# A change to a kernel

A Trainium2 kernel in raw Bass. Each change is traced through the code before it is run; then its result is given, and at the end why.

## The inputs

From the reference program:

~~~python
kernel_name = 'mk_conv_seq_d2_conv_nhwc64_0f0246'
~~~

The reference program's inputs, by name, type and shape:

~~~text
x: float32 [8, 256, 256, 64]
L0_conv_qkv_w: float32 [192, 64]
L0_conv_qkv_b: float32 [192]
L0_conv_proj_w: float32 [64, 64]
L0_conv_proj_b: float32 [64]
L0_conv_logit_scale: float32 [4, 1, 1]
L0_conv_cpb_w1: float32 [512, 2]
L0_conv_cpb_b1: float32 [512]
L0_conv_cpb_w2: float32 [4, 512]
L0_conv_norm1_g: float32 [64]
L0_conv_norm1_b: float32 [64]
L0_conv_norm2_g: float32 [64]
L0_conv_norm2_b: float32 [64]
L0_conv_fc1_w: float32 [256, 64]
L0_conv_fc1_b: float32 [256]
L0_conv_fc2_w: float32 [64, 256]
L0_conv_fc2_b: float32 [64]
L1_conv_w_real: float32 [64, 128, 128]
L1_conv_w_imag: float32 [64, 128, 128]
~~~

## The kernel

This version passes the check below. Parts that the changes do not touch are left out, as marked.

~~~python
from collections import namedtuple
from contextlib import ExitStack
import numpy as np
import concourse.bass as bass
from concourse import mybir
F32 = mybir.dt.float32
ALU = mybir.AluOpType
ACT = mybir.ActivationFunctionType
AX = mybir.AxisListType
P = 128
C = 64
HEADS, HD = 4, 16
WIN = 4
N = WIN * WIN
HID = 256
ROWS = 16
QW = 32
GPS = 4
SLOTS = 8
LAG = 10
PEEL = 16
RELS = (2 * WIN - 1) ** 2
KERNEL = 25
MODES = 128
T = 256
LNUP = 2.0 ** 16
EXP_SET = "natural_log_exp_and_others"
GELU_SET = "gelu_and_others"
# ... lines 29 to 62 left out
def swin_then_fourier(nc, x, qkv_wt, qkv_b, v_b, proj_wt, proj_b, logit_scale, cpb_w1t, cpb_b1, cpb_w2t,
                      n1g, n1b, n2g, n2b, fc1_wt, fc1_b, fc2_wt, fc2_b, w_real, w_imag,
                      coords, pick, parity, mean, dft, inverse, average, out, y, mix):
    B, H, W, _ = x.shape
    NS = B * H // ROWS
    G = NS * GPS
    BL1, NCH = out.shape[0], C
    HALF = W // 2
    xr = x.rearrange("b h w c -> (b h) w c")
    yr = y.rearrange("b h c w -> (b h) c w")
    with ExitStack() as ctx:
        def sb(name, cols):
            return ctx.enter_context(nc.sbuf_tensor(name, [P, cols], F32))
        def sem(name):
            return ctx.enter_context(nc.semaphore(name))
        ps = ctx.enter_context(nc.psum_tensor("ps", [P, 8, 512], F32))
        arena = sb("arena", 2 * T * C)
        used = [0]
        def carve(cols):
            a = used[0]
            used[0] += cols
            assert used[0] <= 2 * T * C
            return arena[:, a:a + cols]
# ... lines 86 to 88 left out
        b1 = carve(2)
# ... lines 90 to 114 left out
        sq = carve(1024)
        ss, ssc, lss = carve(C), [carve(C) for _ in range(2)], carve(C)
        rn = [carve(C).rearrange("p (w s h) -> p w s h", w=2, s=SLOTS) for _ in range(2)]
        kn = carve(512)
        qe = carve(1024)
        kT = carve(512)
        qT = carve(1024).rearrange("p (s q n) -> p s q n", s=SLOTS, q=2)
        prob = [carve(512) for _ in range(2)]
        mx, sm, rs = (carve(4 * SLOTS) for _ in range(3))
        pT = carve(512)
        vexp = carve(1024).rearrange("p (s h e d) -> p s h e d", s=SLOTS, h=HEADS, e=2)
        oT = [carve(512) for _ in range(2)]
        sq1, sq1x, sq2, yg = (carve(512) for _ in range(4))
        x1T, x1r = [carve(512) for _ in range(2)], [carve(512) for _ in range(4)]
        l12, r12 = (carve(1024).rearrange("p (k n) -> p k n", k=2) for _ in range(2))
        ystripe = [sb(f"ystripe{i}", ROWS * HALF)[:, :].rearrange("p (r n) -> p r n", r=ROWS)
                   for i in range(2)]
        NB = 8
        dftm, invm, avgm = sb("dftm", 1024), sb("invm", 512), sb("avgm", 512)
        wri = [sb(f"wri{i}", 2 * P) for i in range(2)]
        vri = [sb(f"vri{i}", 512) for i in range(2)]
        mats = sb("mats", NB * 512)
        amat = [mats[:, i * 512:(i + 1) * 512] for i in range(NB)]
        hT = [mats[:, i * 1024:(i + 1) * 1024].rearrange("p (a n) -> p a n", a=2) for i in (1, 2)]
        rows = sb("rows", NB * 512)
        xch = [rows[:, i * 512:(i + 1) * 512] for i in range(NB)]
        kTx = rows[:, 0:2048].rearrange("p (c s q t) -> p c s q t", c=4, s=SLOTS, q=2)
        pTx = rows[:, 2048:4096].rearrange("p (c q x h n) -> p c q x h n", c=4, q=2, x=SLOTS, h=2)
        kTb = rows[:, 0:2048].rearrange("p (c n) -> p c n", c=4)
        pTb = rows[:, 2048:4096].rearrange("p (c n) -> p c n", c=4)
        orow = arena[:, :].rearrange("p (k n c) -> p k n c", k=2, c=C)
        mmb = [ps[:, 4, :], ps[:, 5, :]]
        acc, tr = ps[:, 6, :], ps[:, 7, :]
        MA, MB = ps[:, 0:2, :], ps[:, 2:4, :]
        SB, PV = ps[:, 4, :], ps[:, 5, :]
        D1, H2 = ps[:, 6, :], ps[:, 7, :]
        VV = ps[:, 4:6, :]
        V1, V2 = VV[:, 0, :], VV[:, 1, :]
        XT = PV
        consts, made, set_up = sem("consts"), sem("made"), sem("set_up")
        made_id, wts = sem("made_id"), sem("wts")
        x_in, y_out = [sem("x_in0"), sem("x_in1")], [sem(f"y_out{i}") for i in range(4)]
        xT_ps, qk_ps, v_ps2, S_ps, pv_ps, proj_ps = (
            sem(n + "_ps") for n in ("xT", "qk", "vproj", "S", "pv", "proj"))
        x1r_in = [sem(f"x1r_in{i}") for i in range(4)]
        xr_in, kTx_in, pTx_in, xTc_sb = sem("xr_in"), sem("kTx_in"), sem("pTx_in"), sem("xTc_sb")
        var_ps, fc1a_ps, fc1b_ps, fc2a_ps, fc2b_ps = (
            sem(n + "_ps") for n in ("var", "fc1a", "fc1b", "fc2a", "fc2b"))
        sq1x_in = sem("sq1x_in")
        xT_sb, squared, logged, rooted, exped, oT_sb = (
            sem(n) for n in ("xT_sb", "squared", "logged", "rooted", "exped", "oT_sb"))
        sq1_sb, sq2_sb, l12_sb, r12_sb = (
            sem(n + "_sb") for n in ("sq1", "sq2", "l12", "r12"))
        gelu0, gelu1 = sem("gelu0"), sem("gelu1")
        qk_sb, vb_sb, summed, clamped, kT_sb, qT_sb = (
            sem(n) for n in ("qk_sb", "vb_sb", "summed", "clamped", "kT_sb", "qT_sb"))
        biased, maxed, prob_sum, prob_rec, pT_sb = (
            sem(n) for n in ("biased", "maxed", "prob_sum", "prob_rec", "pT_sb"))
        dn1_sb, x1_sb, dn2_sb = sem("dn1_sb"), sem("x1_sb"), sem("dn2_sb")
        v0_sb, v1_sb, scaled, kn_sb, qe_sb = (
            sem(n) for n in ("v0_sb", "v1_sb", "scaled", "kn_sb", "qe_sb"))
        shifted, probs, yg_sb, y_sb = (
            sem(n) for n in ("shifted", "probs", "yg_sb", "y_sb"))
        passed = sem("passed")
        w_in = [sem("w_in0"), sem("w_in1")]
        v_ps, v_sb, m_ps, m_sb = sem("v_ps"), sem("v_sb"), sem("m_ps"), sem("m_sb")
        m_out = [sem(f"m_out{i}") for i in range(NB)]
        ch_in = [sem(f"ch_in{i}") for i in range(NB)]
        o_ps, o_act, o_dve, rows_out = sem("o_ps"), sem("o_act"), sem("o_dve"), sem("rows_out")
        def there(g):
            return not isinstance(g.base, int) or 0 <= g.base + g.off < G
        def need(eng, s, g, per=1):
            if there(g):
                assert isinstance(g.base, int) or PEEL + g.off >= 0
                eng.wait_ge(s, g.base * per + (g.off + 1) * per)
        def need_norms(eng, s, g, h):
            if there(g) or there(h):
                eng.wait_ge(s, h.base + (h.off + 3))
        def after(eng, *users):
            for s, g in users:
                if there(g):
                    need(eng, s, g)
                    return
        def settled(eng):
            eng.sem_inc(passed, 1)
        def before(g, n=1):
            return Group(g.base, g.off - n)
        def need_slot(eng, s, g, n, loads=1):
            if there(g):
                r, per = ring(g, n), 16 * loads // n
                eng.wait_ge(s[r], g.base * per + (g.off - r + n) * per)
        def ring(g, n):
            return (g.off + (g.base if isinstance(g.base, int) else 0)) % n
        def over_groups(eng, step, unroll):
            for i in range(PEEL):
                step(i, 0)
            with eng.Fori(PEEL, G, unroll) as s:
                for k in range(unroll):
                    step(s, k)
            for i in range(G, G + LAG):
                step(i, 0)
        def ago(s, k):
            return [Group(s, k - d) for d in range(LAG + 2)]
# ... lines 218 to 220 left out
        def _(sp):
            n = [0]
            def const(dst, src):
                n[0] += 1
                sp.dma_start(dst, src).then_inc(consts, 16)
            sp.wait_ge(set_up, 5)
            for a in range(2):
                const(wqkv[a * C:a * C + C, :], qkv_wt)
# ... lines 229 to 253 left out
            assert 16 * n[0] == consts_in, n[0]
            def mix_loads(c2, j, first):
                if not first:
                    sp.wait_ge(v_ps, c2 * 2 + (j - 1))
                sp.dma_start(wri[j][:, 0:P], w_real[bass.ds(c2 * 2 + j, 1)].rearrange("a m k -> (a m) k")).then_inc(w_in[j], 16)
                sp.dma_start(wri[j][:, P:2 * P], w_imag[bass.ds(c2 * 2 + j, 1)].rearrange("a m k -> (a m) k")).then_inc(w_in[j], 16)
            def mix_store(c2, j):
                sp.wait_ge(m_sb, c2 * 2 + j + 1)
                sp.dma_start(mix[bass.ds(c2 * 2 + j, 1)].rearrange("a p n -> (a p) n"), amat[j]).then_inc(m_out[j], 16)
            mix_loads(0, 0, True)
            mix_loads(0, 1, True)
# ... lines 265 to 271 left out
            def load_x(s, q, g):
                if there(g):
                    need(sp, xT_ps, before(g, 2))
                    for a in range(2):
                        src = xr[bass.ds(s * ROWS + q * WIN, WIN)][:, a * HALF:(a + 1) * HALF, :]
                        sp.dma_start(xin[ring(g, 2)][:, :, a * C:a * C + C], src.rearrange("r p c -> p r c")).then_inc(x_in[ring(g, 2)], 16)
            def copy_x(g):
                if there(g):
                    need(sp, xT_sb, g)
                    sp.dma_start(xr8[ring(g, 8)], xT[ring(g, 2)]).then_inc(xr_in, 16)
            def copy_x1(g):
                if there(g):
                    need(sp, x1_sb, g)
                    sp.dma_start(x1r[ring(g, 4)], x1T[ring(g, 2)]).then_inc(x1r_in[ring(g, 4)], 16)
            def spread_p(g):
                if there(g):
                    need(sp, pT_sb, g)
                    for c in range(4):
                        r = slice(32 * c, 32 * c + 32)
                        sp.dma_start(pTb[r, c, :], pT[r, :]).then_inc(pTx_in, 16)
            def swap_halves(g):
                if there(g):
                    need(sp, sq1_sb, g)
                    for a in range(2):
                        sp.dma_start(sq1x[a * C:a * C + C, :], sq1[(1 - a) * C:(2 - a) * C, :]).then_inc(sq1x_in, 16)
            def spread_k(g):
                if there(g):
                    need(sp, kT_sb, g)
                    for c in range(4):
                        r = slice(32 * c, 32 * c + 32)
                        sp.dma_start(kTb[r, c, :], kT[r, :]).then_inc(kTx_in, 16)
            def store_y(s, h):
                need(sp, y_sb, h)
                u = ring(h, 8) // 2
                for a in range(2):
                    sp.dma_start(
                        yr[bass.ds(s * ROWS + u % 2 * 8, 8), :, a * HALF:(a + 1) * HALF].rearrange("r c n -> c r n"),
                        ystripe[u // 2][a * C:(a + 1) * C, u % 2 * 8:u % 2 * 8 + 8, :]).then_inc(y_out[u], 16)
            def turn(b, k):
                copy_x(Group(b, k - 1))
                copy_x1(Group(b, k - 8))
                swap_halves(Group(b, k - 7))
                spread_p(Group(b, k - 5))
                spread_k(Group(b, k - 3))
            for i in range(PEEL):
                load_x(i // GPS, i % GPS, Group(i, 0))
                turn(i, -1)
                if i % 2 == 0 and i >= 14:
                    store_y((i - 14) // GPS, Group(i - 13, 0))
            with sp.Fori(2, NS // 2) as d:
                for k in range(8):
                    load_x(d * 2 + k // GPS, k % GPS, Group(d * 8, k))
                    turn(d * 8, k - 1)
                    if k % 2 == 0:
                        store_y(d * 2 + (k - 14) // GPS, Group(d * 8, k - 13))
            for i in range(G, G + 14):
                turn(i, -1)
                if i % 2 == 0:
                    store_y((i - 14) // GPS, Group(i - 13, 0))
            for i in range(4):
                sp.wait_ge(y_out[i], 8 * NS)
            for j in range(2):
                sp.wait_ge(m_out[j], 16 * (NCH // 2))
            def channel_in(b, cq, j, before):
                if before is not None:
                    sp.wait_ge(o_ps, before)
                c = cq * NB + j
                sp.dma_start(amat[j], mix[bass.ds(c, 1)].rearrange("a p n -> (a p) n")).then_inc(ch_in[j], 16)
                sp.dma_start(xch[j].rearrange("p (k n) -> p k n", k=2),
                             y[b].rearrange("(k t) c n -> t k c n", k=2)[:, :, bass.ds(c, 1), :].rearrange("t k c n -> t k (c n)")).then_inc(ch_in[j], 16)
            for b in range(BL1):
                for j in range(NB):
                    channel_in(b, 0, j, b * NCH + j + 1 - NB if b else None)
                with sp.Fori(1, NCH // NB) as cq:
                    for j in range(NB):
                        channel_in(b, cq, j, cq * NB + (b * NCH + j + 1 - NB))
        @block.tensor
        def _(pe):
            mm = pe.matmul
            pe.wait_ge(consts, consts_in)
            for k in range(4):
                mm(acc[:, k * RELS:(k + 1) * RELS], cw1[0:2, k * P:(k + 1) * P], cco[0:2, :],
                   start=True, stop=True).then_inc(made, 1)
            pe.wait_ge(set_up, 6)
            for k in range(4):
                ins = mm(tr[0:RELS, 0:HEADS], hid[:, k, :], cw2[:, k, :], start=(k == 0), stop=(k == 3))
            ins.then_inc(made, 1)
            pe.wait_ge(set_up, 8)
            for m in range(N):
                ins = mm(acc[:, 0:N * HEADS].rearrange("p (m h) -> p m h", h=HEADS)[:, m, :], picks[0:RELS, m, :],
                         table[0:RELS, :], start=True, stop=True)
            ins.then_inc(made, 1)
            pe.wait_ge(wts, 8)
            mm(tr[:, 0:HEADS], wpb[0:C + 1, :], bv[0:C + 1, :], start=True, stop=True).then_inc(made, 1)
            pe.wait_ge(wts, 9)
            mm(tr[:, 0:HEADS], ones, b2, start=True, stop=True).then_inc(made, 1)
            pe.wait_ge(wts, 10)
            for k in range(2):
                ins = mm(tr[:, k * 4:k * 4 + 4], w1[0:C, k * P:(k + 1) * P], offs[0:C, :], start=True, stop=True)
            ins.then_inc(made, 1)
            def mix_step(c2, j, first):
                pe.wait_ge(w_in[j], c2 * 32 + 32)
                if not first:
                    pe.wait_ge(v_sb, c2 * 2 + (j - 1))
                mm(mmb[j], wri[j][:, 0:P], dftm[:, 0:512], start=True, stop=False)
                mm(mmb[j], wri[j][:, P:2 * P], dftm[:, 512:1024], start=False, stop=True).then_inc(v_ps, 1)
            def mix_step2(c2, j, first):
                pe.wait_ge(v_sb, c2 * 2 + j + 1)
                if not first:
                    pe.wait_ge(m_sb, c2 * 2 + (j - 1))
                for k in range(2):
                    for r in range(2):
                        ins = mm(ps[:, j, k * T:(k + 1) * T], vri[j][:, r * T + k * P:r * T + (k + 1) * P],
                                 invm[:, r * T:(r + 1) * T], start=(r == 0), stop=(r == 1))
                ins.then_inc(m_ps, 1)
# ... lines 387 to 390 left out
            with pe.Fori(1, NCH // 2) as c2:
                for j in range(2):
                    mix_step(c2, j, False)
                for j in range(2):
                    mix_step2(c2, j, False)
            pe.wait_ge(m_sb, NCH)
            pe.wait_ge(set_up, 15)
            pe.wait_ge(wts, 12)
            pe.wait_ge(made_id, 4)
            def step(s, k):
                i0, i1, i2, i3, i4, i5, i6, i7, i8, i9, i10, i11 = ago(s, k)
                def turn_x(g):
                    if there(g):
                        need_slot(pe, x_in, g, 2, 2)
                        after(pe, (oT_sb, i6), (xT_sb, before(g)))
                        for p in range(4):
                            ins = pe.transpose(XT.rearrange("p (x r j e) -> p r x e j", x=N, r=4, e=2)[:, p],
                                               xin[ring(g, 2)][:, p, :], ident)
                        ins.then_inc(xT_ps, 1)
# ... lines 410 to 418 left out
                def project_v(g):
                    if there(g):
                        need(pe, xTc_sb, g)
                        after(pe, (gelu1, i9), (vb_sb, before(g)))
                        for c in range(4):
                            for a in range(2):
                                ins = mm(MB[:, a, c * C:(c + 1) * C],
                                         xTc[a * C:a * C + C, c * P:(c + 1) * P],
                                         wqkv[a * C:a * C + C, 2 * C:3 * C], start=True, stop=True, tile_position=(a * C, 0))
                        ins.then_inc(v_ps2, 1)
# ... lines 429 to 475 left out
                def variances(g, h):
                    if there(g) or there(h):
                        need(pe, sq1x_in, g, 32)
                        need(pe, sq2_sb, h)
                        need(pe, biased, i4)
                        after(pe, (xT_sb, i0), (oT_sb, i6))
                        if not (there(i4) and there(i6)) and (there(i8) or there(i10)):
                            need_norms(pe, l12_sb, i8, i10)
                        settled(pe)
                        if there(g):
                            for a in range(2):
                                b = 1 - a
                                ins = mm(V1[b * C:b * C + C, :], ones[a * C:a * C + C, a * C:a * C + C],
                                         sq1x[a * C:a * C + C, :], start=True, stop=True, tile_position=(a * C, b * C))
                        if there(h):
                            for a in range(2):
                                ins = mm(V2[a * C:a * C + C, :], ones[a * C:a * C + C, a * C:a * C + C],
                                         sq2[a * C:a * C + C, :], start=True, stop=True, tile_position=(a * C, a * C))
                        ins.then_inc(var_ps, 1)
                def first_layer(g, kk, M, done):
                    if there(g):
# ... lines 497 to 501 left out
                        for a in range(2):
                            ins = mm(M[:, a, :], w1[a * C:a * C + C, kk * P:(kk + 1) * P], x1T[ring(g, 2)][a * C:a * C + C, :],
                                     start=True, stop=True, tile_position=(a * C, 0))
                        ins.then_inc(done, 1)
                def second_layer(g, kk, done):
                    if there(g):
                        if kk == 0:
                            need(pe, gelu0, g)
                            need(pe, yg_sb, before(g))
                        else:
                            need(pe, gelu1, g)
                        for a in range(2):
                            ins = mm(H2[a * C:a * C + C, :], w2[:, kk, :], hT[kk][:, a, :],
                                     start=(kk == 0), stop=(kk == 1), tile_position=(0, a * C))
                        ins.then_inc(done, 1)
                first_layer(i9, 0, MA, fc1a_ps)
                first_layer(i9, 1, MB, fc1b_ps)
                weighted(i6)
                scores(i4)
                project(i7)
                turn_x(i0)
                second_layer(i9, 0, fc2a_ps)
                second_layer(i9, 1, fc2b_ps)
                project_qk(i1)
                project_v(i1)
                variances(i7, i9)
            over_groups(pe, step, 2)
            def channel(b, cq, j, first):
                pe.wait_ge(ch_in[j], cq * 32 + (b * (NCH // NB) + 1) * 32)
                if not first:
                    pe.wait_ge(o_dve if j % 2 else o_act, cq * (NB // 2) + (b * (NCH // 2) + j // 2 + 1 - NB // 2))
                for k in range(2):
                    for r in range(2):
                        ins = mm(ps[:, j, k * T:(k + 1) * T], amat[j][:, r * T + k * P:r * T + (k + 1) * P],
                                 xch[j][:, r * T:(r + 1) * T], start=(r == 0), stop=(r == 1))
                ins.then_inc(o_ps, 1)
            for b in range(BL1):
                for j in range(NB):
                    channel(b, 0, j, b == 0)
                with pe.Fori(1, NCH // NB) as cq:
                    for j in range(NB):
                        channel(b, cq, j, False)
        @block.scalar
        def _(act):
            f = act.activation
            act.wait_ge(consts, consts_in)
            act.wait_ge(set_up, 7)
            f(table[0:RELS, :], table[0:RELS, :], ACT.Sigmoid).then_inc(set_up, 1)
            act.wait_ge(set_up, 13)
            f(scale, scale, ACT.Exp).then_inc(set_up, 1)
            def mix_step(c2, j, first):
                act.wait_ge(v_ps, c2 * 2 + j + 1)
                if not first:
                    act.wait_ge(m_ps, c2 * 2 + (j - 1))
                f(vri[j][:, :], mmb[j], ACT.Copy).then_inc(v_sb, 1)
            for j in range(2):
                mix_step(0, j, True)
            with act.Fori(1, NCH // 2) as c2:
                for j in range(2):
                    mix_step(c2, j, False)
            def step(s, k):
                i0, i1, i2, i3, i4, i5, i6, i7, i8, i9, i10, i11 = ago(s, k)
                def keep_x(g):
                    if there(g):
                        need(act, xT_ps, g)
                        need(act, qk_ps, before(g, 2))
                        need(act, xr_in, before(g), 16)
                        need(act, xTc_sb, before(g, 2))
                        f(xT[ring(g, 2)], XT, ACT.Copy).then_inc(xT_sb, 1)
                def log_norm(g):
                    if there(g):
                        need(act, clamped, g)
                        f(lss, ssc[ring(g, 2)], ACT.Ln, scale=LNUP).then_inc(logged, 1)
                def root_norm(g):
                    if there(g):
                        need(act, logged, g)
                        need(act, qe_sb, before(g, 2))
                        need(act, kn_sb, before(g, 2))
                        f(rn[ring(g, 2)].rearrange("p w s h -> p (w s h)"), lss, ACT.Exp, scale=-0.5, bias=up)\
                            .then_inc(rooted, 1)
                def exponent(g):
                    if there(g):
                        need(act, shifted, g)
                        f(prob[ring(g, 2)], prob[ring(g, 2)], ACT.Exp).then_inc(exped, 1)
                def keep_o(g):
                    if there(g):
                        need(act, pv_ps, g)
                        need(act, proj_ps, before(g, 2))
                        f(oT[ring(g, 2)], PV, ACT.Copy).then_inc(oT_sb, 1)
                def square1(g):
                    if there(g):
                        need(act, proj_ps, g)
                        need(act, sq1x_in, before(g), 32)
                        f(sq1, D1, ACT.Square, bias=be1).then_inc(sq1_sb, 1)
                def square2(g):
                    if there(g):
                        need(act, fc2b_ps, g)
                        need_norms(act, var_ps, i8, i10)
                        f(sq2, H2, ACT.Square, bias=be2).then_inc(sq2_sb, 1)
                def log_norms(g, h):
                    if there(g) or there(h):
                        need_norms(act, var_ps, g, h)
                        k = slice(0 if there(g) else 1, 2 if there(h) else 1)
                        f(l12[:, k, :], VV[:, k, :], ACT.Ln, bias=eps).then_inc(l12_sb, 1)
                def root_norms(g, h):
                    if there(g) or there(h):
                        need_norms(act, l12_sb, g, h)
                        need(act, dn1_sb, before(g))
                        need(act, dn2_sb, before(h))
                        k = slice(0 if there(g) else 1, 2 if there(h) else 1)
                        f(r12[:, k, :], l12[:, k, :], ACT.Exp, scale=-0.5).then_inc(r12_sb, 1)
                def gelu(g, kk, M, ready, free, done):
                    if there(g):
                        need(act, ready, g)
                        need(act, free, before(g))
                        f(hT[kk], M, ACT.Gelu, bias=b1[:, kk:kk + 1]).then_inc(done, 1)
                keep_o(i6)
                gelu(i9, 0, MA, fc1a_ps, fc2a_ps, gelu0)
                gelu(i9, 1, MB, fc1b_ps, fc2b_ps, gelu1)
                square1(i7)
                keep_x(i0)
                act.preload_act_table_set(EXP_SET)
                square2(i9)
                log_norm(i2)
                root_norm(i2)
                exponent(i4)
                log_norms(i7, i9)
                root_norms(i7, i9)
                act.preload_act_table_set(GELU_SET)
            over_groups(act, step, 4)
            def put(b, cq, j):
                act.wait_ge(o_ps, cq * NB + (b * NCH + j + 1))
                f(orow[:, :, :, bass.ds(cq * NB + j, 1)].rearrange("p k n c -> p (k n) c"),
                  ps[:, j, :].unsqueeze(2), ACT.Copy).then_inc(o_act, 1)
            for i in range(4):
                act.wait_ge(y_out[i], 8 * NS)
            for b in range(BL1):
                if b:
                    act.wait_ge(rows_out, 64 * b)
                with act.Fori(0, NCH // NB) as cq:
                    for j in range(0, NB, 2):
                        put(b, cq, j)
                act.wait_ge(o_dve, (b + 1) * NCH // 2)
                act.wait_ge(o_act, (b + 1) * NCH // 2)
                for k in range(2):
                    for hh in range(2):
                        act.dma_start(out[b, k * P:(k + 1) * P, hh * 128:(hh + 1) * 128, :].rearrange("t n c -> t (n c)"),
                                      orow[:, k, hh * 128:(hh + 1) * 128, :].rearrange("p n c -> p (n c)"))\
                            .then_inc(rows_out, 16)
            act.wait_ge(rows_out, 64 * BL1)
        @block.vector
        def _(dve):
            tt, ts, stt = dve.tensor_tensor, dve.tensor_scalar, dve.scalar_tensor_tensor
            dve.memset(bqkv, 0.0).then_inc(set_up, 1)
            dve.memset(eps, 1e-5).then_inc(set_up, 1)
            dve.memset(up, float(8.0 * np.log(2.0))).then_inc(set_up, 1)
            dve.memset(bv, 1.0).then_inc(set_up, 1)
            dve.memset(b2, 1.0).then_inc(set_up, 1)
            dve.wait_ge(consts, consts_in)
            dve.tensor_reduce(rsum[:, 0:1], wp, AX.X, ALU.add).then_inc(wts, 1)
            dve.tensor_reduce(rsum[0:C + 1, 1:2], wpb[0:C + 1, 0:C], AX.X, ALU.add).then_inc(wts, 1)
            dve.tensor_reduce(rsum[:, 2:4], w2, AX.X, ALU.add).then_inc(wts, 1)
            dve.wait_ge(wts, 3)
            ts(rsum[:, 4:5], rsum[:, 0:1], 1.0 / C, None, ALU.mult).then_inc(wts, 1)
            ts(rsum[0:C + 1, 5:6], rsum[0:C + 1, 1:2], 1.0 / C, None, ALU.mult).then_inc(wts, 1)
            ts(rsum[:, 6:8], rsum[:, 2:4], 1.0 / C, None, ALU.mult).then_inc(wts, 1)
            dve.wait_ge(wts, 6)
            ts(wpb[0:C + 1, :], wpb[0:C + 1, :], rsum[0:C + 1, 5:6], None, ALU.subtract).then_inc(wts, 1)
            for k in range(2):
                ins = ts(w2[:, k, :], w2[:, k, :], rsum[:, 6 + k:7 + k], None, ALU.subtract)
            ins.then_inc(wts, 1)
            for e in range(2):
                ins = ts(wpe[:, e, :], wp, rsum[:, 4:5], par[:, 2 + e:3 + e], ALU.subtract, ALU.mult)
            dve.wait_ge(made, 4)
            for k in range(4):
                ins = ts(hid[:, k, :], acc[:, k * RELS:(k + 1) * RELS], cb1[:, k:k + 1], 0.0, ALU.add, ALU.max)
            ins.then_inc(set_up, 1)
            dve.wait_ge(made, 5)
# ... lines 680 to 685 left out
            for e in range(2):
                tt(relb[:, :, :, e], relt[0], relt[1], ALU.add).then_inc(set_up, 1)
            ts(scale, scale, float(np.float32(np.log(100.0))), None, ALU.min).then_inc(set_up, 1)
            dve.wait_ge(made, 7)
            dve.tensor_copy(be1, tr[:, 0:1]).then_inc(wts, 1)
            dve.wait_ge(made, 8)
            ts(be2, b2[:, 0:1], tr[:, 0:1], None, ALU.subtract).then_inc(wts, 1)
            dve.wait_ge(made, 9)
            tt(b1, b1, tr[:, 0:8:4], ALU.add).then_inc(wts, 1)
            tt(o12, o1, o2, ALU.add).then_inc(wts, 1)
            dve.wait_ge(set_up, 14)
            dve.tensor_copy(rsum[:, 0:1], eps).then_inc(set_up, 1)
            def mix_step(c2, j, first):
                dve.wait_ge(m_ps, c2 * 2 + j + 1)
                if not first:
                    dve.wait_ge(m_out[j], c2 * 16)
                tt(amat[j], ps[:, j, :], avgm[:, :], ALU.add).then_inc(m_sb, 1)
            for j in range(2):
                mix_step(0, j, True)
            with dve.Fori(1, NCH // 2) as c2:
                for j in range(2):
                    mix_step(c2, j, False)
            def step(s, k):
                i0, i1, i2, i3, i4, i5, i6, i7, i8, i9, i10, i11 = ago(s, k)
                def qk_out(g):
                    if there(g):
                        need(dve, qk_ps, g)
                        need(dve, qe_sb, before(g, 2))
                        tt(qk[ring(g, 2)].rearrange("p w s n -> p s w n"),
                           MA.rearrange("p a (s w n) -> p (a s) w n", s=4, w=2),
                           bqkv[:, 0:2 * C].rearrange("p (w n) -> p w n", w=2).unsqueeze(1).to_broadcast([P, SLOTS, 2, C]),
                           ALU.add).then_inc(qk_sb, 1)
                def v_out(g):
                    if there(g):
                        need(dve, v_ps2, g)
                        need(dve, v1_sb, before(g, 4))
                        dve.tensor_copy(vb[ring(g, 4)].rearrange("p (a n) -> p a n", a=2), MB[:, :, 0:256]).then_inc(vb_sb, 1)
                def regroup_x(g):
                    if there(g):
                        need(dve, xT_sb, g)
                        need(dve, v_ps2, before(g))
                        dve.tensor_copy(xTc.rearrange("p (c s t) -> p c s t", c=4, s=4),
                                        xT[ring(g, 2)].rearrange("p (s c t) -> p c s t", s=4, c=4)).then_inc(xTc_sb, 1)
                def sum_squares(g):
                    if there(g):
                        need(dve, squared, g)
                        need(dve, clamped, before(g))
                        dve.tensor_reduce(ss, sq.rearrange("p (n d) -> p n d", d=HD), AX.X, ALU.add).then_inc(summed, 1)
                def turn_k(g):
                    if there(g):
                        need(dve, kn_sb, g)
                        need(dve, S_ps, before(g))
                        dve.transpose(kT, kn).then_inc(kT_sb, 1)
                def turn_q(g):
                    if there(g):
                        need(dve, qe_sb, g)
                        need(dve, S_ps, before(g))
                        dve.transpose(qT.rearrange("p s q n -> p (s q n)"), qe).then_inc(qT_sb, 1)
                def bias(g):
                    if there(g):
                        need(dve, S_ps, g)
                        tt(prob[ring(g, 2)].rearrange("p (q x t) -> p q x t", q=2, x=SLOTS),
                           SB.rearrange("p (q x t) -> p q x t", q=2, x=SLOTS),
                           relb.rearrange("p q m e -> p q (m e)").unsqueeze(2).to_broadcast([P, 2, SLOTS, 2 * N]),
                           ALU.add).then_inc(biased, 1)
                def maximum(g):
                    if there(g):
                        need(dve, biased, g)
                        need(dve, shifted, before(g))
                        dve.tensor_reduce(mx.rearrange("p (n e) -> p n e", e=2), prob[ring(g, 2)].rearrange("p (n m e) -> p n e m", m=N, e=2), AX.X, ALU.max)\
                            .then_inc(maxed, 1)
                def sum_prob(g):
                    if there(g):
                        need(dve, exped, g)
                        dve.tensor_reduce(sm.rearrange("p (n e) -> p n e", e=2), prob[ring(g, 2)].rearrange("p (n m e) -> p n e m", m=N, e=2), AX.X, ALU.add)\
                            .then_inc(prob_sum, 1)
                def invert(g):
                    if there(g):
                        need(dve, prob_sum, g)
                        need(dve, probs, before(g))
                        dve.reciprocal(rs, sm).then_inc(prob_rec, 1)
                def turn_prob(g):
                    if there(g):
                        need(dve, probs, g)
                        need(dve, pv_ps, before(g))
                        dve.transpose(pT, prob[ring(g, 2)]).then_inc(pT_sb, 1)
                def normed1(g):
                    if there(g):
                        need_norms(dve, r12_sb, i8, i10)
                        need(dve, x1_sb, before(g))
                        stt(D1, D1, be1, r12[:, 0, :], ALU.add, ALU.mult).then_inc(dn1_sb, 1)
                def add1(g):
                    if there(g):
                        need(dve, dn1_sb, g)
                        need(dve, xr_in, g, 16)
                        need(dve, y_sb, before(g, 4))
                        need(dve, fc1b_ps, before(g, 2))
                        need_slot(dve, x1r_in, before(g, 2), 4)
                        stt(x1T[ring(g, 2)], D1, g1, xr8[ring(g, 8)], ALU.mult, ALU.add).then_inc(x1_sb, 1)
                def normed2(g):
                    if there(g):
                        need_norms(dve, r12_sb, i8, i10)
                        need(dve, yg_sb, before(g))
                        stt(H2, H2, be2, r12[:, 1, :], ALU.add, ALU.mult).then_inc(dn2_sb, 1)
                def gain2(g):
                    if there(g):
                        need(dve, dn2_sb, g)
                        need(dve, y_sb, before(g))
                        ts(yg, H2, g2, o12, ALU.mult, ALU.add).then_inc(yg_sb, 1)
                regroup_x(i1)
                normed1(i8)
                add1(i8)
                normed2(i10)
                gain2(i10)
                turn_prob(i5)
                sum_squares(i2)
                bias(i4)
                maximum(i4)
                turn_k(i3)
                turn_q(i3)
                qk_out(i1)
                v_out(i1)
                sum_prob(i4)
                invert(i4)
            over_groups(dve, step, 8)
            def put(b, cq, j):
                dve.wait_ge(o_ps, cq * NB + (b * NCH + j + 1))
                dve.tensor_copy(orow[:, :, :, bass.ds(cq * NB + j, 1)].rearrange("p k n c -> p (k n) c"),
                                ps[:, j, :].unsqueeze(2)).then_inc(o_dve, 1)
            for i in range(4):
                dve.wait_ge(y_out[i], 8 * NS)
            for b in range(BL1):
                if b:
                    dve.wait_ge(rows_out, 64 * b)
                with dve.Fori(0, NCH // NB) as cq:
                    for j in range(1, NB, 2):
                        put(b, cq, j)
        @block.gpsimd
        def _(pool):
            tt = pool.tensor_tensor
            pool.memset(ident, 0.0).then_inc(made_id, 1)
            pool.wait_ge(made_id, 1)
            pool.affine_select(out=ident, in_=ident, compare_op=ALU.not_equal, fill=1.0, base=0,
                               pattern=[[-1, P]], channel_multiplier=1).then_inc(made_id, 1)
            pool.memset(qe, 0.0).then_inc(made_id, 1)
            pool.memset(rows[:, :], 0.0).then_inc(made_id, 1)
            pool.wait_ge(made_id, 4)
            pool.wait_ge(consts, consts_in)
            pool.wait_ge(set_up, 15)
            def step(s, k):
                i0, i1, i2, i3, i4, i5, i6, i7, i8, i9, i10, i11 = ago(s, k)
                def square(g):
                    if there(g):
                        need(pool, qk_sb, g)
                        need(pool, summed, before(g))
                        q = qk[ring(g, 2)].rearrange("p w s n -> p (w s n)")
                        tt(sq, q, q, ALU.mult).then_inc(squared, 1)
                def clamp(g):
                    if there(g):
                        need(pool, summed, g)
                        need(pool, logged, before(g, 2))
                        settled(pool)
                        pool.tensor_scalar(ssc[ring(g, 2)], ss, 1e-24, None, ALU.max).then_inc(clamped, 1)
                def expand_v(g):
                    if there(g):
                        need(pool, vb_sb, g)
                        need(pool, pv_ps, before(g))
                        for e, done in ((0, v0_sb), (1, v1_sb)):
                            tt(vexp.rearrange("p s h e d -> p (s h) e d")[:, :, e, :],
                               vb[ring(g, 4)].rearrange("p (n d) -> p n d", d=HD),
                               par[:, e:e + 1].unsqueeze(2).to_broadcast([P, 32, HD]), ALU.mult).then_inc(done, 1)
                def scale_norm(g):
                    if there(g):
                        need(pool, rooted, g)
                        r = rn[ring(g, 2)][:, 0]
                        tt(r, r, scale.unsqueeze(1).to_broadcast([P, SLOTS, HEADS]), ALU.mult).then_inc(scaled, 1)
                def norm_k(g):
                    if there(g):
                        need(pool, rooted, g)
                        need(pool, kT_sb, before(g))
                        tt(kn.rearrange("p (n d) -> p n d", d=HD),
                           qk[ring(g, 2)][:, 1].rearrange("p s (h d) -> p (s h) d", d=HD),
                           rn[ring(g, 2)][:, 1].rearrange("p s h -> p (s h)").unsqueeze(2).to_broadcast([P, 32, HD]),
                           ALU.mult).then_inc(kn_sb, 1)
                def norm_q(g):
                    if there(g):
                        need(pool, scaled, g)
                        need(pool, qT_sb, before(g))
                        tt(bass.AP(tensor=qe.tensor, offset=qe.offset, ap=[qe.ap[0], [64, 16], [48, 2], [1, HD]]),
                           qk[ring(g, 2)][:, 0].rearrange("p s (q h d) -> p (s q) h d", q=2, h=2),
                           rn[ring(g, 2)][:, 0].rearrange("p s (q h) -> p (s q) h", q=2).unsqueeze(3).to_broadcast([P, 16, 2, HD]),
                           ALU.mult).then_inc(qe_sb, 1)
                def shift(g):
                    if there(g):
                        need(pool, maxed, g)
                        pr = prob[ring(g, 2)].rearrange("p (n m e) -> p n m e", m=N, e=2)
                        tt(pr, pr, mx.rearrange("p (n e) -> p n e", e=2).unsqueeze(2).to_broadcast([P, N, N, 2]), ALU.subtract).then_inc(shifted, 1)
                def divide(g):
                    if there(g):
                        need(pool, prob_rec, g)
                        pr = prob[ring(g, 2)].rearrange("p (n m e) -> p n m e", m=N, e=2)
                        tt(pr, pr, rs.rearrange("p (n e) -> p n e", e=2).unsqueeze(2).to_broadcast([P, N, N, 2]), ALU.mult).then_inc(probs, 1)
                def add2(g):
                    if there(g):
                        need(pool, yg_sb, g)
                        need_slot(pool, x1r_in, g, 4)
                        r = ring(g, 8)
                        if r % 2 == 0:
                            if there(before(g, 8)):
                                pool.wait_ge(y_out[r // 2], g.base * 4 + (g.off - r) * 4)
                        v = "p (x r j e) -> p x r e j"
                        tt(ystripe[r // GPS][:, r % GPS * WIN:(r % GPS + 1) * WIN, :].rearrange("p r (x e j) -> p x r e j", x=N, j=WIN),
                           yg.rearrange(v, r=WIN, j=WIN, e=2), x1r[ring(g, 4)].rearrange(v, r=WIN, j=WIN, e=2),
                           ALU.add).then_inc(y_sb, 1)
                divide(i5)
                square(i2)
# ... lines 902 to 923 left out
def kernel(**inputs):
# ... lines 925 to 928 left out
    for name, a in arrays_of(inputs).items():
        arrays[f"in_{name}"] = a
        args.append(nc.dram_tensor(f"in_{name}", a.shape, F32, kind="ExternalInput").ap())
    shape = tuple(inputs["x"].shape)
    args.append(nc.dram_tensor("out", shape, F32, kind="ExternalOutput").ap())
    b, h, w, c = shape
    args.append(nc.dram_tensor("y", (b, h, c, w), F32, kind="Internal").ap())
    args.append(nc.dram_tensor("mix", (C, P, 2 * T), F32, kind="Internal").ap())
# ... lines 937 to 940 left out
~~~

## The check

Each version is built for the chip and then run in the instruction-level simulator with its race detector on. The run must end, and the outputs must be finite and agree with the reference within bounds. A version can fail by a data race, a semaphore race, a deadlock, NaN or inf, wrong values, a read of memory that it has not written, or a refusal by the build. The simulator fills memory that was never written with NaN and refuses most reads of bytes that still belong to an earlier tile. The race detector takes semaphore waits and drains, with what follows from them, as order. Queue order serves between TensorE's matmuls and transposes, except in the row-tile case below; on another engine it does not order a compute instruction's write after an earlier compute instruction's read, whatever the distance. It also counts as data races, when nothing orders them, two engines on one PSUM bank and 32-partition quadrant, reads included; two matmuls from different row tiles of one tiling mode into one bank and quadrant; and two Pool instructions in which different Q7 cores both read or both write the same 16 partitions, the cores being counted from each operand's start partition. A wait on an engine's compute instruction covers its earlier compute instructions. Most reads of SBUF or PSUM bytes last written under another tensor's name are refused, padding included.

## Change 1, to the kernel above

~~~diff
--- before.py
+++ after.py
@@ -127,8 +127,8 @@
         sq1, sq1x, sq2, yg = (carve(512) for _ in range(4))
         x1T, x1r = [carve(512) for _ in range(2)], [carve(512) for _ in range(4)]
         l12, r12 = (carve(1024).rearrange("p (k n) -> p k n", k=2) for _ in range(2))
-        ystripe = [sb(f"ystripe{i}", ROWS * HALF)[:, :].rearrange("p (r n) -> p r n", r=ROWS)
-                   for i in range(2)]
+        stripe = [sb(f"ystripe{i}", ROWS * HALF) for i in range(2)]
+        ystripe = [t[:, :].rearrange("p (r n) -> p r n", r=ROWS) for t in stripe]
         NB = 8
         dftm, invm, avgm = sb("dftm", 1024), sb("invm", 512), sb("avgm", 512)
         wri = [sb(f"wri{i}", 2 * P) for i in range(2)]
@@ -137,7 +137,8 @@
         amat = [mats[:, i * 512:(i + 1) * 512] for i in range(NB)]
         hT = [mats[:, i * 1024:(i + 1) * 1024].rearrange("p (a n) -> p a n", a=2) for i in (1, 2)]
         rows = sb("rows", NB * 512)
-        xch = [rows[:, i * 512:(i + 1) * 512] for i in range(NB)]
+        xch = [rows[:, i * 512:(i + 1) * 512] for i in range(NB)] + \
+              [stripe[i // 4][:, i % 4 * 512:(i % 4 + 1) * 512] for i in range(NB)]
         kTx = rows[:, 0:2048].rearrange("p (c s q t) -> p c s q t", c=4, s=SLOTS, q=2)
         pTx = rows[:, 2048:4096].rearrange("p (c q x h n) -> p c q x h n", c=4, q=2, x=SLOTS, h=2)
         kTb = rows[:, 0:2048].rearrange("p (c n) -> p c n", c=4)
@@ -179,8 +180,10 @@
         w_in = [sem("w_in0"), sem("w_in1")]
         v_ps, v_sb, m_ps, m_sb = sem("v_ps"), sem("v_sb"), sem("m_ps"), sem("m_sb")
         m_out = [sem(f"m_out{i}") for i in range(NB)]
-        ch_in = [sem(f"ch_in{i}") for i in range(NB)]
-        o_ps, o_act, o_dve, rows_out = sem("o_ps"), sem("o_act"), sem("o_dve"), sem("rows_out")
+        ch_in = [sem(f"ch_in{i}") for i in range(2 * NB)]
+        half_in = [sem(f"half_in{i}") for i in range(NB)]
+        o_ps, o_act, o_dve = sem("o_ps"), sem("o_act"), sem("o_dve")
+        rows_out = [sem(f"rows_out{k}") for k in range(2)]
         def there(g):
             return not isinstance(g.base, int) or 0 <= g.base + g.off < G
         def need(eng, s, g, per=1):
@@ -329,22 +332,47 @@
                 if i % 2 == 0:
                     store_y((i - 14) // GPS, Group(i - 13, 0))
             for i in range(4):
-                sp.wait_ge(y_out[i], 8 * NS)
+                sp.wait_ge(y_out[i], 16 * NS)
             for j in range(2):
                 sp.wait_ge(m_out[j], 16 * (NCH // 2))
-            def channel_in(b, cq, j, before):
-                if before is not None:
-                    sp.wait_ge(o_ps, before)
-                c = cq * NB + j
-                sp.dma_start(amat[j], mix[bass.ds(c, 1)].rearrange("a p n -> (a p) n")).then_inc(ch_in[j], 16)
+            def half_of(c, z):
+                sp.dma_start(amat[z].rearrange("p (a n) -> p a n", a=2),
+                             mix[bass.ds(c + z % 4 * 2, 2)].rearrange("a p n -> p a n")[:, :, z // 4 * 256:(z // 4 + 1) * 256])\
+                    .then_inc(half_in[z], 16)
+            def channel_in(b, c, j):
                 sp.dma_start(xch[j].rearrange("p (k n) -> p k n", k=2),
-                             y[b].rearrange("(k t) c n -> t k c n", k=2)[:, :, bass.ds(c, 1), :].rearrange("t k c n -> t k (c n)")).then_inc(ch_in[j], 16)
+                             y[b].rearrange("(k t) c n -> t k c n", k=2)[:, :, bass.ds(c + j % NB, 1), :].rearrange("t k c n -> t k (c n)"))\
+                    .then_inc(ch_in[j], 16)
+            def refill(b, u, e, nexts):
+                g = u * 2 + e
+                (cA, _), (c1, b1), (c2, b2_) = nexts
+                for z in range(NB):
+                    sp.wait_ge(o_ps, g * NB + (b * NCH + z + 1))
+                    half_of(cA, z)
+                    if z < 4:
+                        if b1 is not None:
+                            channel_in(b1, c1, (1 - e) * NB + 4 + z)
+                    elif b2_ is not None:
+                        channel_in(b2_, c2, e * NB + z - 4)
+            for z in range(4):
+                half_of(0, z)
+                channel_in(0, 0, 2 * z)
+                channel_in(0, 0, 2 * z + 1)
+            for z in range(4, NB):
+                half_of(0, z)
+            for z in range(4):
+                channel_in(0, NB, NB + z)
+            LAST = NCH // NB // 2 - 1
             for b in range(BL1):
-                for j in range(NB):
-                    channel_in(b, 0, j, b * NCH + j + 1 - NB if b else None)
-                with sp.Fori(1, NCH // NB) as cq:
-                    for j in range(NB):
-                        channel_in(b, cq, j, cq * NB + (b * NCH + j + 1 - NB))
+                with sp.Fori(0, LAST) as u:
+                    for e in range(2):
+                        c = u * (2 * NB) + e * NB
+                        refill(b, u, e, ((c + NB, b), (c + NB, b), (c + 2 * NB, b)))
+                nb = b + 1 if b + 1 < BL1 else None
+                c = LAST * 2 * NB
+                refill(b, LAST, 0, ((c + NB, b), (c + NB, b), (0, nb)))
+                if nb is not None:
+                    refill(b, LAST, 1, ((0, nb), (0, nb), (NB, nb)))
         @block.tensor
         def _(pe):
             mm = pe.matmul
@@ -526,21 +554,28 @@
                 project_v(i1)
                 variances(i7, i9)
             over_groups(pe, step, 2)
-            def channel(b, cq, j, first):
-                pe.wait_ge(ch_in[j], cq * 32 + (b * (NCH // NB) + 1) * 32)
+            def pair(b, u, e, z, first):
+                g = u * 2 + e
+                k, q = z // 4, z % 4
+                pe.wait_ge(half_in[z], g * 16 + (b * (NCH // NB) + 1) * 16)
+                if k == 0:
+                    for a in range(2):
+                        pe.wait_ge(ch_in[e * NB + q * 2 + a], u * 16 + (b * (NCH // NB // 2) + 1) * 16)
                 if not first:
-                    pe.wait_ge(o_dve if j % 2 else o_act, cq * (NB // 2) + (b * (NCH // 2) + j // 2 + 1 - NB // 2))
-                for k in range(2):
+                    pe.wait_ge(o_dve if z % 2 else o_act, g * 4 + (b * (NCH // 2) + z // 2 + 1 - 4))
+                for a in range(2):
                     for r in range(2):
-                        ins = mm(ps[:, j, k * T:(k + 1) * T], amat[j][:, r * T + k * P:r * T + (k + 1) * P],
-                                 xch[j][:, r * T:(r + 1) * T], start=(r == 0), stop=(r == 1))
+                        ins = mm(ps[:, z, a * T:(a + 1) * T], amat[z][:, (a * 2 + r) * P:(a * 2 + r + 1) * P],
+                                 xch[e * NB + q * 2 + a][:, r * T:(r + 1) * T], start=(r == 0), stop=(r == 1))
                 ins.then_inc(o_ps, 1)
             for b in range(BL1):
-                for j in range(NB):
-                    channel(b, 0, j, b == 0)
-                with pe.Fori(1, NCH // NB) as cq:
-                    for j in range(NB):
-                        channel(b, cq, j, False)
+                for e in range(2):
+                    for z in range(NB):
+                        pair(b, 0, e, z, b == 0 and e == 0)
+                with pe.Fori(1, NCH // NB // 2) as u:
+                    for e in range(2):
+                        for z in range(NB):
+                            pair(b, u, e, z, False)
         @block.scalar
         def _(act):
             f = act.activation
@@ -617,8 +652,8 @@
                         f(hT[kk], M, ACT.Gelu, bias=b1[:, kk:kk + 1]).then_inc(done, 1)
                 keep_o(i6)
                 gelu(i9, 0, MA, fc1a_ps, fc2a_ps, gelu0)
+                square1(i7)
                 gelu(i9, 1, MB, fc1b_ps, fc2b_ps, gelu1)
-                square1(i7)
                 keep_x(i0)
                 act.preload_act_table_set(EXP_SET)
                 square2(i9)
@@ -629,26 +664,33 @@
                 root_norms(i7, i9)
                 act.preload_act_table_set(GELU_SET)
             over_groups(act, step, 4)
-            def put(b, cq, j):
-                act.wait_ge(o_ps, cq * NB + (b * NCH + j + 1))
-                f(orow[:, :, :, bass.ds(cq * NB + j, 1)].rearrange("p k n c -> p (k n) c"),
-                  ps[:, j, :].unsqueeze(2), ACT.Copy).then_inc(o_act, 1)
+            def put(b, g, z):
+                act.wait_ge(o_ps, g * NB + (b * NCH + z + 1))
+                f(orow[:, z // 4, :, bass.ds(g * NB + z % 4 * 2, 2)].rearrange("p n c -> p c n"),
+                  ps[:, z, :].rearrange("p (c n) -> p c n", c=2), ACT.Copy).then_inc(o_act, 1)
+            def store(b, k):
+                act.wait_ge(o_dve, (b + 1) * (NCH // 2) - (1 - k) * 2)
+                act.wait_ge(o_act, (b + 1) * (NCH // 2) - (1 - k) * 2)
+                for hh in range(2):
+                    act.dma_start(out[b, k * P:(k + 1) * P, hh * 128:(hh + 1) * 128, :].rearrange("t n c -> t (n c)"),
+                                  orow[:, k, hh * 128:(hh + 1) * 128, :].rearrange("p n c -> p (n c)"))\
+                        .then_inc(rows_out[k], 16)
             for i in range(4):
-                act.wait_ge(y_out[i], 8 * NS)
+                act.wait_ge(y_out[i], 16 * NS)
             for b in range(BL1):
-                if b:
-                    act.wait_ge(rows_out, 64 * b)
-                with act.Fori(0, NCH // NB) as cq:
-                    for j in range(0, NB, 2):
-                        put(b, cq, j)
-                act.wait_ge(o_dve, (b + 1) * NCH // 2)
-                act.wait_ge(o_act, (b + 1) * NCH // 2)
-                for k in range(2):
-                    for hh in range(2):
-                        act.dma_start(out[b, k * P:(k + 1) * P, hh * 128:(hh + 1) * 128, :].rearrange("t n c -> t (n c)"),
-                                      orow[:, k, hh * 128:(hh + 1) * 128, :].rearrange("p n c -> p (n c)"))\
-                            .then_inc(rows_out, 16)
-            act.wait_ge(rows_out, 64 * BL1)
+                for z in range(0, NB, 2):
+                    if b and z % 4 == 0:
+                        act.wait_ge(rows_out[z // 4], 32 * b)
+                    put(b, 0, z)
+                with act.Fori(1, NCH // NB - 1) as g:
+                    for z in range(0, NB, 2):
+                        put(b, g, z)
+                for z in range(0, NB, 2):
+                    put(b, NCH // NB - 1, z)
+                    if z % 4 == 2:
+                        store(b, z // 4)
+            for k in range(2):
+                act.wait_ge(rows_out[k], 32 * BL1)
         @block.vector
         def _(dve):
             tt, ts, stt = dve.tensor_tensor, dve.tensor_scalar, dve.scalar_tensor_tensor
@@ -699,7 +741,9 @@
                 dve.wait_ge(m_ps, c2 * 2 + j + 1)
                 if not first:
                     dve.wait_ge(m_out[j], c2 * 16)
-                tt(amat[j], ps[:, j, :], avgm[:, :], ALU.add).then_inc(m_sb, 1)
+                tt(amat[j].rearrange("p (k r q) -> p r k q", k=2, r=2),
+                   ps[:, j, :].rearrange("p (r k q) -> p r k q", k=2, r=2),
+                   avgm[:, :].rearrange("p (r k q) -> p r k q", k=2, r=2), ALU.add).then_inc(m_sb, 1)
             for j in range(2):
                 mix_step(0, j, True)
             with dve.Fori(1, NCH // 2) as c2:
@@ -808,18 +852,20 @@
                 sum_prob(i4)
                 invert(i4)
             over_groups(dve, step, 8)
-            def put(b, cq, j):
-                dve.wait_ge(o_ps, cq * NB + (b * NCH + j + 1))
-                dve.tensor_copy(orow[:, :, :, bass.ds(cq * NB + j, 1)].rearrange("p k n c -> p (k n) c"),
-                                ps[:, j, :].unsqueeze(2)).then_inc(o_dve, 1)
+            def put(b, g, z):
+                dve.wait_ge(o_ps, g * NB + (b * NCH + z + 1))
+                dve.tensor_copy(orow[:, z // 4, :, bass.ds(g * NB + z % 4 * 2, 2)].rearrange("p n c -> p c n"),
+                                ps[:, z, :].rearrange("p (c n) -> p c n", c=2)).then_inc(o_dve, 1)
             for i in range(4):
-                dve.wait_ge(y_out[i], 8 * NS)
+                dve.wait_ge(y_out[i], 16 * NS)
             for b in range(BL1):
-                if b:
-                    dve.wait_ge(rows_out, 64 * b)
-                with dve.Fori(0, NCH // NB) as cq:
-                    for j in range(1, NB, 2):
-                        put(b, cq, j)
+                for z in range(1, NB, 2):
+                    if b and z % 4 == 1:
+                        dve.wait_ge(rows_out[z // 4], 32 * b)
+                    put(b, 0, z)
+                with dve.Fori(1, NCH // NB) as g:
+                    for z in range(1, NB, 2):
+                        put(b, g, z)
         @block.gpsimd
         def _(pool):
             tt = pool.tensor_tensor
~~~

### Trace

1. The hunks in order.
- The ystripe tensors get a second name, `stripe`, and `xch` grows from 8 to 16 slots. Slots 8..15 lie in the two stripes.
- `ch_in` becomes 16 semaphores, `half_in` adds 8, and `rows_out` becomes two.
- SP waits `y_out` at 16*NS, and its channel loads become `half_of`, `channel_in` and `refill`.
- PE `channel` becomes `pair(b, u, e, z)`: bank z holds two channels of one time half.
- ACT runs `square1(i7)` before the second gelu.
- ACT `put`/`store` change and use `rows_out[k]`.
- The DVE mix add writes `amat[j]` with permuted columns.
- The DVE `put` and its waits change.

2. Is 16*NS reachable for each `y_out[i]`? G = 4*NS. `store_y` runs once in the peel (i=14), four times for each d from 2 to NS//2-1, and seven times in the tail: 1 + 4(NS/2-2) + 7 = 2*NS calls. Each call makes two DMAs of 16 on one of four semaphores.
- The ring values run 1, 3, 5, 7, so u runs 0, 1, 2, 3 evenly: NS/2 calls x 32 = 16*NS each. This agrees with `add2`, which waits 32 per 8 groups.
- The old 8*NS was half of the total. The new value is the full total, so it is met exactly at the end and means every store has landed.

3. Do the stripes fit, and are they free? A stripe has ROWS*HALF columns; W = 256 columns per row gives HALF = 128, so 2048 = 4 x 512. Slots 8..11 lie in stripe 0 and 12..15 in stripe 1. Their last users are the Pool writes, covered by `y_sb`, and the store DMAs, covered by the full `y_out` wait that SP makes before any `channel_in`. The tensor name is the same, and the DMA writes each slot before PE reads it.

4. Are `mats` and `rows` free at that point? `amat[0]` and `amat[1]` are covered by the `m_out` waits at 16*32 = 512. `amat[2..5]` hold `hT`, last read by `second_layer`, which leads to fc2b, the norms, `yg_sb`, `y_sb` and the store. `rows` was read for scores and weighted sums, whose results feed the same stores. Slots 6 and 7 of `amat` had no earlier reader.

5. Layout of the mix data. The DVE input is `ps` as (r k q), the output `(k r q)`: the column r*256+k*128+q goes to k*256+r*128+q. `avgm` is viewed as (r k q), matching its old order. `mix` therefore stores half k in columns k*256..k*256+255.
- `half_of(c, z)` takes channels c+2(z%4) and the next one, columns (z//4)*256 onward, into `amat[z]` as (a, r, q).
- PE reads `(a * 2 + r) * P`. For z=5: k=1, q=1, a=1, r=0 reads columns 256..383, which is channel c+3, half 1, r=0. That is the operand the formula needs.
- The moving operand is `xch[e*8+q*2+a]`, channel c+q*2+a, columns r*256. The contraction is the old one.
- In bank z, group a=0 is finished before the `start` of a=1 clears the bits, so its data stay.

6. Output copies. `orow[:, z // 4, :, ds(g*8+z%4*2, 2)]` as p c n is [128,2,256], and bank z as (c n) is [128,2,256]. For g=7, z=7: k=1, channels 62 and 63, in range. ACT has even z and DVE odd z; each reads its own bank. Both engines may access PSUM and SBUF with fp32.

7. Do the prefetched slots hold the right channels? Prologue: slots 0..7 hold channels 0..7, all eight halves of g=0, and slots 8..11 hold channels 8..11.
- g=0 refill: z=0..3 loads halves for c=8 and slots 12..15 with channels 12..15. z=4..7 loads slots 0..3 with channels 16..19.
- g=1: slots 4..7 get channels 20..23, slots 8..11 get 24..27.
- Middle, u=1, e=0, c=16, g=2: slots 12..15 get 28..31, slots 0..3 get 32..35.
- u=2, e=1, c=40, g=5: slots 4..7 get 52..55, slots 8..11 get 56..59.
- Last, c=48, g=6: slots 12..15 get 60..63, slots 0..3 go to the next image. g=7 then loads the next image's halves, slots 4..7, and channels 8..11. With no next image nothing needs it, and `None` skips those loads.

8. Is each slot free when overwritten? `refill` waits `o_ps >= g*8 + b*64 + z+1`. `amat[z]` is read only by pair z. Slots (1-e)*8+4.. were last read by z=6,7 of group g-1. Slot e*8+0 and +1 are read by z=0 and 4, refilled at z=4 and 5; +2 and +3 are read by z=1 and 5, refilled at z=6 and 7. Each read lies at or before the awaited `o_ps` increment, which the wait closes.

9. Load counts. `half_in[z]` rises 16 per group: g=0 awaits 16, g=3 awaits 64, g=7 awaits 128, image 1 g=0 awaits (8+1)*16 = 144. `ch_in` rises 16 per u: 16, 32, 48, 64, then (4+1)*16 = 80. A later load on either semaphore is issued only after PE consumed the previous one, so no two loads share a semaphore in flight. That meets the Trainium skill's DMA page, which asks for one semaphore per in-flight slot. For k=1 no `ch_in` wait stands, but pair q of the same group waited for the same slots.

10. PSUM reuse. Pair z of group g awaits g*4+b*32+z//2-3. For g=1, z=6 this is 4, the ACT put of z=6 in g=0. For g=7, z=5 it is 27, the DVE put of z=5 in g=6. The first eight pairs have no such wait, but `half_in` follows SP's wait for all stores, whose chain includes the last reads of every bank. The Trainium skill's PSUM page makes two engines on one bank and quadrant an error; these waits keep them apart.

11. Stores. Each engine puts 4 times per group, 32 per image. `store(b, 0)` awaits 32(b+1)-2, which includes z=0,2 on ACT and z=1,3 on DVE of g=7 but not z>=4. `store(b, 1)` awaits 32(b+1). Reuse waits `rows_out[z//4] >= 32*b` before the first k=0 put and the first k=1 put on both engines; two DMAs of 16 per k and image give that count. The ACT loop runs g=1..6 with g=0 and 7 outside; DVE runs 0 and 1..7. Nothing in ACT's store wait depends on a later ACT put, so no cycle.

12. The ACT swap. `square1(i7)` awaits `proj_ps`, and on PE `project(i7)` precedes `second_layer`, where `gelu1` is first awaited in printed order. Would a cycle arise? It would if `first_layer`, `weighted`, `scores` or `project` awaited this step's `gelu1`, directly or through another engine; their waiting lines are partly left out. Their banks are MA/MB, 5, 4 and 6, and `gelu1` touches only MB, read after `first_layer` itself fills it. No printed line makes the cycle.

13. Did anyone use `sq1_sb` as cover for the gelu? `swap_halves` uses it for `sq1` only. `second_layer` awaits `gelu1` directly, and `project_v` has its own `(gelu1, i9)`. `xT_sb` still follows both. `square1` keeps its `sq1x_in` wait, and the table set is still the gelu set.

14. Arena under `orow`. ACT and DVE both await full `y_out` before the first put, and each put awaits `o_ps`. The semaphores grow by 17 to about 110 of the 256 on the core, of which some are reserved. SBUF gets no new tensor.

15. Weighing: no fault follows from the printed lines. The riskiest new access is the refill of `xch[e*8+z-4]` while the same group is being multiplied; `sp.wait_ge(o_ps, g * NB + (b * NCH + z + 1))` closes it. The residual doubt is the hidden waits around the swapped ACT calls. The forecast is a pass.

Verdict before the run: it passes the check (chance of passing: 86 in 100).

### Result

The version passed the check.

## Why change 1 passed

A near version failed with a data race:

~~~text
RaceCondition: Single-core race (core 0)
WRITE(ystripe0) without proper synchronization with prior op READ(ystripe0) that updates y_out1 to 2032, but this WRITE only waited on y_out1 >= 2016. Both are SDMA packets (numbered per (queue, engine) ring, over the whole run, in the order their producers registered them): prior is packets on HWDGE queue of SP (qSPDynamicHW) engines 0,1,2,3,4,5,6,7,8,9,10,11,12,13,14,15 (#7907 on engine 0); current is packets on HWDGE queue of SP (qSPDynamicHW) engines 0,1,2,3,4,5,6,7,8,9,10,11,12,13,14,15 (#7931 on engine 0): the two DMAs spray these bytes over their engines differently (or the simulator do [cut]
[cut]
~~~

From that version to this one:

~~~diff
--- before.py
+++ after.py
@@ -333,5 +333,5 @@
                     store_y((i - 14) // GPS, Group(i - 13, 0))
             for i in range(4):
-                sp.wait_ge(y_out[i], 8 * NS)
+                sp.wait_ge(y_out[i], 16 * NS)
             for j in range(2):
                 sp.wait_ge(m_out[j], 16 * (NCH // 2))
@@ -677,5 +677,5 @@
                         .then_inc(rows_out[k], 16)
             for i in range(4):
-                act.wait_ge(y_out[i], 8 * NS)
+                act.wait_ge(y_out[i], 16 * NS)
             for b in range(BL1):
                 for z in range(0, NB, 2):
@@ -858,5 +858,5 @@
                                 ps[:, z, :].rearrange("p (c n) -> p c n", c=2)).then_inc(o_dve, 1)
             for i in range(4):
-                dve.wait_ge(y_out[i], 8 * NS)
+                dve.wait_ge(y_out[i], 16 * NS)
             for b in range(BL1):
                 for z in range(1, NB, 2):
~~~

The easiest place to break is the new use of the stripes. `xch` slots 8..15 lie in `stripe`, and SP loads channels into them while `store_y` may still be reading them. `sp.wait_ge(y_out[i], 16 * NS)` covers those last reads. There are 2*NS calls of `store_y` over four semaphores, with two DMAs of 16 per call, so each semaphore totals 16*NS.

The near version waited for 8*NS, half of that. Its message reports a write of `ystripe0` against a read that updates `y_out1` to 2032, with only 2016 awaited. These numbers fit NS = 128 (inferred, not printed). The total is then 2048, 2032 is the first DMA of the last store on that semaphore, and 2016 is the last wait in `add2`, (512-8)*4, which reaches SP through `y_sb`. The writer is likely a prologue load `channel_in(0, NB, NB + z)` into slot 10 or 11, the columns which that store reads.

The three changed waits bring the count to the total. The rule comes from the message and from the Trainium skill's DMA page: two DMAs on one queue that spray the shared bytes over their engines differently are not ordered by the queue, and the full completion count orders them.

The old kernel kept 8*NS safely for the stripes, because its `xch` lay wholly in `rows` and nothing wrote the stripes after their last store.

On a chip. No chip run of this version is shown, and a pass in the simulator leaves that open.

The trace in hindsight. The forecast was right. Step 2 decided it, with 1 + 4(NS/2-2) + 7 = 2*NS calls and 16*NS per semaphore; step 3 tied that full wait to the stripe slots. The slot, load and put counts of steps 7 to 11 also recount correctly, as does step 14's total of 110 semaphores. 

Steps 12 and 13 rested partly on left-out lines of `first_layer`, `weighted`, `scores` and `project`. The pass settles for the simulator that swapping `square1` and the second gelu makes no cycle. It also settles that the prefetched slots and the permuted `mix` columns give right values there.

To carry over. When a later phase reuses a buffer that DMAs were reading, total the increments of each completion semaphore over peel, loop and tail, and check that the wait before the first overwrite equals the full total.
